# Rebalancing the WKV and router-split steps of each wave across the Vector, Scalar and GpSimd engines

A Trainium2 kernel in raw Bass, reviewed for correctness before it was run.

## The reference

~~~python
import numpy as np
import jax
import jax.numpy as jnp
def _softmax(x, axis=-1):
    return jax.nn.softmax(x, axis=axis)
def _gelu(x):
    return jax.nn.gelu(x, approximate=True)
def _silu(x):
    return jax.nn.silu(x)
def _sigmoid(x):
    return jax.nn.sigmoid(x)
def _layernorm(x, axis=-1, eps=1e-05):
    m = jnp.mean(x, axis=axis, keepdims=True)
    v = jnp.var(x, axis=axis, keepdims=True)
    return (x - m) / jnp.sqrt(v + eps)
def _scatter_add(tgt, idx, src, axis=0):
    return tgt.at[idx].add(src)
def _segment_sum(src, seg, n):
    return jax.ops.segment_sum(src, seg, n)
kernel_name = 'mk_decoder_preln_d1_seqx_r8_6ad89b'
def setup_inputs(seed: int=0):
    np.random.seed(seed)
    _w = jnp.asarray
    def _rec_inputs():
        import jax
        import jax.numpy as jnp
        _rk = jax.random.key(seed)
        x = 0.000341 + 1 * jax.random.normal(jax.random.fold_in(_rk, 1), (16, 128, 256), jnp.float32)
        _lenS = 128 - jax.random.randint(jax.random.fold_in(_rk, 7), (16,), 0, max(1, 128 // 4) + 1, jnp.int32)
        _lenS2 = 128 - jax.random.randint(jax.random.fold_in(_rk, 8), (16,), 0, max(1, 128 // 4) + 1, jnp.int32)
        _ctx_2048P = jax.random.normal(jax.random.fold_in(_rk, 11), (16, 16, 256), jnp.float32)
        _ctx_2048c = jax.random.dirichlet(jax.random.fold_in(_rk, 511), 0.3 * jnp.ones((16,), jnp.float32), (16, 128))
        _ctx_2048t = jnp.einsum('bsk,bkd->bsd', _ctx_2048c, _ctx_2048P)
        _ctx_2048t = _ctx_2048t * jax.lax.rsqrt(jnp.mean(jnp.square(_ctx_2048t)) + 1e-12) * 0.953939
        ctx_2048 = -1.47943e-05 + 1.00017 * (_ctx_2048t + 0.3 * jax.random.normal(jax.random.fold_in(_rk, 611), (16, 128, 256), jnp.float32))
        return (x, ctx_2048)
    x, ctx_2048 = _rec_inputs()
    def _L0_attn_setup():
        import jax, jax.numpy as jnp
        import numpy as np
        HID = 256
        NH = 32
        QLR = 192
        KVLR = 64
        DR = 64
        DN = 128
        DV = 128
        DQK = DN + DR
        EPS = 1e-06
        ROPE_BASE = 10000.0
        def rms_norm(x, w):
            return x * jax.lax.rsqrt(jnp.mean(x * x, axis=-1, keepdims=True) + EPS) * w
        def apply_rope(x, pos):
            d = x.shape[-1]
            inv_freq = 1.0 / ROPE_BASE ** (jnp.arange(0, d, 2, dtype=jnp.float32) / d)
            freqs = pos[:, None].astype(jnp.float32) * inv_freq
            cos = jnp.cos(freqs)[None, :, None, :]
            sin = jnp.sin(freqs)[None, :, None, :]
            x1, x2 = (x[..., :d // 2], x[..., d // 2:])
            return jnp.concatenate([x1 * cos - x2 * sin, x1 * sin + x2 * cos], axis=-1)
        key = jax.random.key(seed)
        ks = jax.random.split(key, 8)
        s = 0.02
        return {'hidden_states': jax.random.normal(ks[0], (1, 256, HID), jnp.float32), 'q_a_w': jax.random.normal(ks[1], (HID, QLR), jnp.float32) * s, 'q_a_ln_w': jnp.ones((QLR,), jnp.float32), 'q_b_w': jax.random.normal(ks[2], (QLR, NH * DQK), jnp.float32) * s, 'kv_a_w': jax.random.normal(ks[3], (HID, KVLR + DR), jnp.float32) * s, 'kv_a_ln_w': jnp.ones((KVLR,), jnp.float32), 'kv_b_w': jax.random.normal(ks[4], (KVLR, NH * (DN + DV)), jnp.float32) * s, 'o_w': jax.random.normal(ks[5], (NH * DV, HID), jnp.float32) * s}
    _L0_attn_all = _L0_attn_setup()
    _L0_attn_in = {k: v for k, v in _L0_attn_all.items() if k in ('q_a_w', 'q_a_ln_w', 'q_b_w', 'kv_a_w', 'kv_a_ln_w', 'kv_b_w', 'o_w')}
    del _L0_attn_all
    def _L0_xattn_setup():
        import jax, jax.numpy as jnp
        import numpy as np
        def _wkv(time_decay, time_first, k, v):
            w = -jnp.exp(time_decay)
            u = time_first
            B, T, C = k.shape
            aa = jnp.zeros((B, C), dtype=k.dtype)
            bb = jnp.zeros((B, C), dtype=k.dtype)
            pp = jnp.full((B, C), -1e+38, dtype=k.dtype)
            def step(carry, kv_t):
                aa, bb, pp = carry
                kt, vt = kv_t
                ww = u + kt
                q = jnp.maximum(pp, ww)
                e1 = jnp.exp(pp - q)
                e2 = jnp.exp(ww - q)
                y_t = (e1 * aa + e2 * vt) / (e1 * bb + e2)
                ww2 = pp + w
                q2 = jnp.maximum(ww2, kt)
                e1b = jnp.exp(ww2 - q2)
                e2b = jnp.exp(kt - q2)
                new_carry = (e1b * aa + e2b * vt, e1b * bb + e2b, q2)
                return (new_carry, y_t)
            ks = jnp.transpose(k, (1, 0, 2))
            vs = jnp.transpose(v, (1, 0, 2))
            _, ys = jax.lax.scan(step, (aa, bb, pp), (ks, vs))
            return jnp.transpose(ys, (1, 0, 2))
        key = jax.random.key(seed)
        k1, k2, k3, k4 = jax.random.split(key, 4)
        B, T, C = (8, 128, 256)
        return {'batch_size': B, 'seq_len': T, 'embedding_dim': C, 'time_decay': jax.random.normal(k1, (C,), dtype=jnp.float32), 'time_first': jax.random.normal(k2, (C,), dtype=jnp.float32), 'k': jax.random.normal(k3, (B, T, C), dtype=jnp.float32), 'v': jax.random.normal(k4, (B, T, C), dtype=jnp.float32)}
    _L0_xattn_all = _L0_xattn_setup()
    _L0_xattn_in = {k: v for k, v in _L0_xattn_all.items() if k in ('time_decay', 'time_first')}
    del _L0_xattn_all
    def _L0_ffn_setup():
        import jax, jax.numpy as jnp
        import numpy as np
        B, S, H = (2, 128, 256)
        E, K = (8, 2)
        F = 176
        FS = 704
        NORM_TOPK = False
        def _swiglu(x, wg, wu, wd):
            return jax.nn.silu(x @ wg) * (x @ wu) @ wd
        key = jax.random.key(seed)
        ks = jax.random.split(key, 9)
        s = 0.02
        return {'hidden_states': jax.random.normal(ks[0], (B, S, H), dtype=jnp.float32), 'Wr': jax.random.normal(ks[1], (H, E), dtype=jnp.float32) * s, 'Wg': jax.random.normal(ks[2], (E, H, F), dtype=jnp.float32) * s, 'Wu': jax.random.normal(ks[3], (E, H, F), dtype=jnp.float32) * s, 'Wd': jax.random.normal(ks[4], (E, F, H), dtype=jnp.float32) * s, 'Sg': jax.random.normal(ks[5], (H, FS), dtype=jnp.float32) * s, 'Su': jax.random.normal(ks[6], (H, FS), dtype=jnp.float32) * s, 'Sd': jax.random.normal(ks[7], (FS, H), dtype=jnp.float32) * s, 'Wsg': jax.random.normal(ks[8], (H, 1), dtype=jnp.float32) * s}
    _L0_ffn_all = _L0_ffn_setup()
    _L0_ffn_in = {k: v for k, v in _L0_ffn_all.items() if k in ('Wr', 'Wg', 'Wu', 'Wd', 'Sg', 'Su', 'Sd', 'Wsg')}
    del _L0_ffn_all
    return {'x': x, 'ctx_2048': ctx_2048, 'L0_attn_q_a_w': _L0_attn_in['q_a_w'], 'L0_attn_q_a_ln_w': _L0_attn_in['q_a_ln_w'], 'L0_attn_q_b_w': _L0_attn_in['q_b_w'], 'L0_attn_kv_a_w': _L0_attn_in['kv_a_w'], 'L0_attn_kv_a_ln_w': _L0_attn_in['kv_a_ln_w'], 'L0_attn_kv_b_w': _L0_attn_in['kv_b_w'], 'L0_attn_o_w': _L0_attn_in['o_w'], 'L0_xattn_time_decay': _L0_xattn_in['time_decay'], 'L0_xattn_time_first': _L0_xattn_in['time_first'], 'L0_ffn_Wr': _L0_ffn_in['Wr'], 'L0_ffn_Wg': _L0_ffn_in['Wg'], 'L0_ffn_Wu': _L0_ffn_in['Wu'], 'L0_ffn_Wd': _L0_ffn_in['Wd'], 'L0_ffn_Sg': _L0_ffn_in['Sg'], 'L0_ffn_Su': _L0_ffn_in['Su'], 'L0_ffn_Sd': _L0_ffn_in['Sd'], 'L0_ffn_Wsg': _L0_ffn_in['Wsg']}
def reference(x, ctx_2048, L0_attn_q_a_w, L0_attn_q_a_ln_w, L0_attn_q_b_w, L0_attn_kv_a_w, L0_attn_kv_a_ln_w, L0_attn_kv_b_w, L0_attn_o_w, L0_xattn_time_decay, L0_xattn_time_first, L0_ffn_Wr, L0_ffn_Wg, L0_ffn_Wu, L0_ffn_Wd, L0_ffn_Sg, L0_ffn_Su, L0_ffn_Sd, L0_ffn_Wsg):
    import jax
    import jax.numpy as jnp
    def _L0_attn_ref(hidden_states, q_a_w, q_a_ln_w, q_b_w, kv_a_w, kv_a_ln_w, kv_b_w, o_w):
        import jax, jax.numpy as jnp
        import numpy as np
        HID = 256
        NH = 32
        QLR = 192
        KVLR = 64
        DR = 64
        DN = 128
        DV = 128
        DQK = DN + DR
        EPS = 1e-06
        ROPE_BASE = 10000.0
        def rms_norm(x, w):
            return x * jax.lax.rsqrt(jnp.mean(x * x, axis=-1, keepdims=True) + EPS) * w
        def apply_rope(x, pos):
            d = x.shape[-1]
            inv_freq = 1.0 / ROPE_BASE ** (jnp.arange(0, d, 2, dtype=jnp.float32) / d)
            freqs = pos[:, None].astype(jnp.float32) * inv_freq
            cos = jnp.cos(freqs)[None, :, None, :]
            sin = jnp.sin(freqs)[None, :, None, :]
            x1, x2 = (x[..., :d // 2], x[..., d // 2:])
            return jnp.concatenate([x1 * cos - x2 * sin, x1 * sin + x2 * cos], axis=-1)
        B, S, _ = hidden_states.shape
        q = rms_norm(hidden_states @ q_a_w, q_a_ln_w) @ q_b_w
        q = q.reshape(B, S, NH, DQK)
        q_pass, q_rot = (q[..., :DN], q[..., DN:])
        ckv = hidden_states @ kv_a_w
        c_kv, k_rot = (ckv[..., :KVLR], ckv[..., KVLR:])
        kv = rms_norm(c_kv, kv_a_ln_w) @ kv_b_w
        kv = kv.reshape(B, S, NH, DN + DV)
        k_pass, v = (kv[..., :DN], kv[..., DN:])
        pos = jnp.arange(S)
        q_rot = apply_rope(q_rot, pos)
        k_rot = apply_rope(k_rot[:, :, None, :], pos)[:, :, 0, :]
        scale = DQK ** (-0.5)
        scores = (jnp.einsum('bqhd,bkhd->bhqk', q_pass, k_pass) + jnp.einsum('bqhd,bkd->bhqk', q_rot, k_rot)) * scale
        causal = jnp.tril(jnp.ones((S, S), dtype=bool))
        scores = jnp.where(causal[None, None], scores, jnp.finfo(scores.dtype).min)
        p = jax.nn.softmax(scores, axis=-1)
        out = jnp.einsum('bhqk,bkhd->bqhd', p, v).reshape(B, S, NH * DV)
        return out @ o_w
    def _L0_xattn_ref(batch_size, seq_len, embedding_dim, time_decay, time_first, k, v):
        import jax, jax.numpy as jnp
        import numpy as np
        def _wkv(time_decay, time_first, k, v):
            w = -jnp.exp(time_decay)
            u = time_first
            B, T, C = k.shape
            aa = jnp.zeros((B, C), dtype=k.dtype)
            bb = jnp.zeros((B, C), dtype=k.dtype)
            pp = jnp.full((B, C), -1e+38, dtype=k.dtype)
            def step(carry, kv_t):
                aa, bb, pp = carry
                kt, vt = kv_t
                ww = u + kt
                q = jnp.maximum(pp, ww)
                e1 = jnp.exp(pp - q)
                e2 = jnp.exp(ww - q)
                y_t = (e1 * aa + e2 * vt) / (e1 * bb + e2)
                ww2 = pp + w
                q2 = jnp.maximum(ww2, kt)
                e1b = jnp.exp(ww2 - q2)
                e2b = jnp.exp(kt - q2)
                new_carry = (e1b * aa + e2b * vt, e1b * bb + e2b, q2)
                return (new_carry, y_t)
            ks = jnp.transpose(k, (1, 0, 2))
            vs = jnp.transpose(v, (1, 0, 2))
            _, ys = jax.lax.scan(step, (aa, bb, pp), (ks, vs))
            return jnp.transpose(ys, (1, 0, 2))
        assert seq_len <= 128
        return _wkv(time_decay, time_first, k, v)
    def _L0_ffn_ref(hidden_states, Wr, Wg, Wu, Wd, Sg, Su, Sd, Wsg):
        import jax, jax.numpy as jnp
        import numpy as np
        B, S, H = (2, 128, 256)
        E, K = (8, 2)
        F = 176
        FS = 704
        NORM_TOPK = False
        def _swiglu(x, wg, wu, wd):
            return jax.nn.silu(x @ wg) * (x @ wu) @ wd
        b, s, h = hidden_states.shape
        x = hidden_states.reshape(-1, h)
        router_logits = x @ Wr
        probs = jax.nn.softmax(router_logits.astype(jnp.float32), axis=-1)
        routing_weights, selected = jax.lax.top_k(probs, K)
        if NORM_TOPK:
            routing_weights = routing_weights / routing_weights.sum(-1, keepdims=True)
        routing_weights = routing_weights.astype(x.dtype)
        C = jnp.einsum('tk,tke->te', routing_weights, jax.nn.one_hot(selected, E, dtype=x.dtype))
        expert_out = jax.vmap(lambda wg, wu, wd: _swiglu(x, wg, wu, wd))(Wg, Wu, Wd)
        moe_out = jnp.einsum('te,eth->th', C, expert_out)
        shared = _swiglu(x, Sg, Su, Sd)
        shared = jax.nn.sigmoid(x @ Wsg) * shared
        out = (moe_out + shared).reshape(b, s, h)
        return out
    x = x + _L0_attn_ref(_layernorm(x, axis=-1), L0_attn_q_a_w, L0_attn_q_a_ln_w, L0_attn_q_b_w, L0_attn_kv_a_w, L0_attn_kv_a_ln_w, L0_attn_kv_b_w, L0_attn_o_w)
    x = x + _L0_xattn_ref(16, 128, 256, L0_xattn_time_decay, L0_xattn_time_first, _layernorm(x, axis=-1), ctx_2048)
    x = x + _L0_ffn_ref(_layernorm(x, axis=-1), L0_ffn_Wr, L0_ffn_Wg, L0_ffn_Wu, L0_ffn_Wd, L0_ffn_Sg, L0_ffn_Su, L0_ffn_Sd, L0_ffn_Wsg)
    return x
_drawn_inputs = setup_inputs
def setup_inputs(seed=0):
    import zlib
    import numpy as np
    out = dict(_drawn_inputs(seed))
    spreads = {'L0_attn_q_a_ln_w': (1.0, 0.6), 'L0_attn_kv_a_ln_w': (1.0, 0.6)}
    factors = {'L0_attn_q_a_w': 8.0,
     'L0_attn_q_b_w': 8.0,
     'L0_ffn_Wr': 8.0,
     'L0_ffn_Wg': 8.0,
     'L0_ffn_Wu': 8.0,
     'L0_ffn_Wd': 8.0,
     'L0_ffn_Sg': 5.137,
     'L0_ffn_Su': 5.086,
     'L0_ffn_Sd': 5.099,
     'L0_ffn_Wsg': 8.0}
    for name, (base, spread) in spreads.items():
        noise = np.random.default_rng([zlib.crc32(name.encode()), seed]).standard_normal(out[name].shape)
        drawn = base * np.exp(spread * noise) if base else spread * noise
        out[name] = jnp.asarray(drawn.astype(out[name].dtype))
    for name, factor in factors.items():
        out[name] = (out[name] * factor).astype(out[name].dtype)
    return out
~~~

## The kernel before

This version passed the check below.

Parts that the change does not touch are left out, as marked.

~~~python
import concourse.bass as bass
from concourse import mybir
from contextlib import ExitStack, contextmanager
import numpy as np
F32 = mybir.dt.float32
F32R = mybir.dt.float32r
BF16 = mybir.dt.bfloat16
ALU = mybir.AluOpType
ACT = mybir.ActivationFunctionType
AX = mybir.AxisListType
B, S, D = 16, 128, 256
TOK = B * S
KT = D // 128
CH = 512
NCH = TOK // CH
BC = CH // S
NH, QLR, KVLR, DR, DN, DV = 32, 192, 64, 64, 128, 128
QR2 = QLR - 128
HG = 4
NG = NH // HG
NP = HG // 2
QUADS = NCH * BC
SCALE = float(DN + DR) ** -0.5
E, TOPK, FE, FS = 8, 2, 176, 704
FF = E * FE + FS
FT = -(-FF // 128)
NR = E + 1
NEG = -1e38
SEG = S + 1
LN_EPS, RMS_EPS = 1e-5, 1e-6
WT = 256
WB = WT // S
NW = TOK // WT
WAVES = CH // WT
SEGS = KT * WB
PARTS = 17
LINKS = 18
MCOL = 128 + 2 * QR2 + KVLR + 2 * DR
VCOL = KVLR + D
LEAD = 6
MW_SLOTS = (6, 7, 8, 10)
WO_SLOTS = (2, 3)
PIECE = 2 * FF // 4
PIECES = ([("gu", k, a, PIECE, 128) for k in range(KT) for a in range(0, 2 * FF, PIECE)]
          + [("d", 0, a, 4, 128) for a in range(0, FT - 1, 4)] + [("d", 0, FT - 1, 1, FF - 128 * (FT - 1))])
def fw(f):
    return min(128, FF - 128 * f)
class Linked:
    def __init__(self, eng, sem):
        self.eng, self.sem, self.base, self.made = eng, sem, 0, 0
    def start(self, base):
        self.base, self.made = base, 0
    def link(self, result):
        result.then_inc(self.sem, 1)
        self.made += 1
        self.eng.wait_ge(self.sem, self.base + self.made)
def decoder_program(nc, xT_d, ctx_d, td_d, tf_d, qaw_d, qaln_d, kvw_d, kvln_d, head_d, wr_d,
                    wgu_d, wd_d, rope_d, mask_d, ident_d, low_d, sel_d, out_d):
    stack = ExitStack()
    with stack:
        def sem(name):
            return stack.enter_context(nc.semaphore(name))
        def sb(ctx, name, shape, dt=F32):
            return ctx.enter_context(nc.sbuf_tensor(name, shape, dt))
        x = sb(stack, "x", [128, KT, TOK])
        ident = sb(stack, "ident", [128, 128])
        mean_w = sb(stack, "mean_w", [128, 128])
        power = sb(stack, "power", [128, WB])
        td = sb(stack, "td", [128, KT])
        tf = sb(stack, "tf", [128, KT])
        wr = sb(stack, "wr", [128, KT, NR])
        low = sb(stack, "low", [128, E, E])
        ps = stack.enter_context(nc.psum_tensor("ps", [128, 8, CH], F32))
        xw = sb(stack, "xw", [128, KT, WT])
        sqw = sb(stack, "sqw", [128, KT, WT])
        stat = sb(stack, "stat", [128, WB])
        rinv = sb(stack, "rinv", [128, WB])
        v = sb(stack, "v", [128, SEGS, S])
        wdec = sb(stack, "wdec", [128, SEGS, SEG])
        kp, pp, e1b, e2b, g, aa, bb = (sb(stack, n, [128, SEGS, SEG]) for n in
                                       ("kp", "pp", "e1b", "e2b", "g", "aa", "bb"))
        qq, e1, e2 = (sb(stack, n, [128, SEGS, S]) for n in ("qq", "e1", "e2"))
        lg = sb(stack, "lg", [128, WB, NR])
        pr = sb(stack, "pr", [128, WB, E])
        rt = sb(stack, "rt", [128, 2, WB])
        gt, eq = (sb(stack, n, [128, WB, E, E]) for n in ("gt", "eq"))
        rank = sb(stack, "rank", [128, WB, E])
        cw = sb(stack, "cw", [128, WB, NR])
        cwp = sb(stack, "cwp", [128, WB, 2 * NR], F32R)
        att = ExitStack()
        maskf = sb(att, "maskf", [128, S])
# ... lines 92 to 132 left out
        sel = sb(ffn, "sel", [2 * NR, FT * 128], F32R)
        hh = sb(ffn, "hh", [128, KT, 2 * CH], F32R)
        hl = sb(ffn, "hl", [128, KT, 2 * CH], F32R)
        cT = sb(ffn, "cT", [2 * NR, 2 * CH], F32R)
        staging = ExitStack()
# ... lines 138 to 144 left out
        ffn.close()
        x_in = [sem(f"x_in{t}") for t in range(NCH)]
        w_in, const_in, raw_m_in, raw_v_in, v_in, sel_in, out_done = (sem(n) for n in (
            "w_in", "const_in", "raw_m_in", "raw_v_in", "v_in", "sel_in", "out_done"))
        stage_in = [sem("stage_in0"), sem("stage_in1")]
        const_set = sem("const_set")
        cast_set = sem("cast_set")
        pmean_done, pxc_done, psq_done, pvar_done, psd_done, pxn_done = (sem(n) for n in (
            "pmean_done", "pxc_done", "psq_done", "pvar_done", "psd_done", "pxn_done"))
        qproj_done, qsq_done, qsum_done, qsd_done, qn_done = (sem(n) for n in (
            "qproj_done", "qsq_done", "qsum_done", "qsd_done", "qn_done"))
        kvproj_done, kvsq_done, kvsum_done, kvsd_done, ckn_done, ckvT_done, ckv_set, keys_done = (
            sem(n) for n in ("kvproj_done", "kvsq_done", "kvsum_done", "kvsd_done", "ckn_done",
                             "ckvT_done", "ckv_set", "keys_done"))
        prep_chain = sem("prep_chain")
        mw_done, mwh_set, mwl_set, rot_set, wo_done, woh_set, wol_set = (sem(n) for n in (
            "mw_done", "mwh_set", "mwl_set", "rot_set", "wo_done", "woh_set", "wol_set"))
        qp_done, qs_set, qu_set, qcos_set, q_set = (sem(n) for n in (
            "qp_done", "qs_set", "qu_set", "qcos_set", "q_set"))
        s_done, max_done, p_done, pT_done, pT_set, pv_done, o_done, oT_done, oTh_set, oTl_set = (
            sem(n) for n in ("s_done", "max_done", "p_done", "pT_done", "pT_set", "pv_done",
                             "o_done", "oT_done", "oTh_set", "oTl_set"))
        rsum_set, y_done, y_added = sem("rsum_set"), sem("y_done"), sem("y_added")
        piece_h, piece_l, sel_set = sem("piece_h"), sem("piece_l"), sem("sel_set")
        decay_exp, wkv_ready = sem("decay_exp"), sem("wkv_ready")
        mean_done, xc_done, sq_done, var_done, stat_set, rinv_set, r_done, xn_done = (sem(n) for n in (
            "mean_done", "xc_done", "sq_done", "var_done", "stat_set", "rinv_set", "r_done", "xn_done"))
        (pp_set, d1_set, d2_set, d3_set, d4_set, e1b_set, e2b_set, e1_set, e2_set, g_set, states_set, e2v_set,
         e1a_set, n_set, wkv_done) = (
            sem(n) for n in ("pp_set", "d1_set", "d2_set", "d3_set", "d4_set", "e1b_set", "e2b_set", "e1_set",
                             "e2_set", "g_set", "states_set", "e2v_set", "e1a_set", "n_set", "wkv_done"))
        hh_set, hl_set, logit_done, lmax_set, lexp_set, cw_set, cT_done, cT_set = (sem(n) for n in (
            "hh_set", "hl_set", "logit_done", "lmax_set", "lexp_set", "cw_set", "cT_done", "cT_set"))
        primed = (gate_done, up_done, share_done, tanh_done, gated_done, mix_done, prod_done, acth_set, actl_set,
                  down_done, z_added) = [
            sem(n) for n in ("gate_done", "up_done", "share_done", "tanh_done", "gated_done", "mix_done",
                             "prod_done", "acth_set", "actl_set", "down_done", "z_added")]
        primed_set = sem("primed_set")
        wave_chain = sem("wave_chain")
        S_BANK, PT_BANK, PV_BANK, OT_BANK, Q_BANK, Y_BANK = 0, 2, 3, 4, 5, 6
        WO_BANK, MW_BANK = Y_BANK, Y_BANK + 1
        G_BANK, U_BANK, C_BANK, Z_BANK, W_BANK = 0, 2, 4, 5, 7
        def bank(i):
            return ps[:, i, :]
        def toks(t):
            return bass.ds(t * CH, CH)
        def f32(ap):
            return ap.bitcast(F32)
# ... lines 193 to 196 left out
        def wtoks(w):
            return bass.ds(w * WT, WT)
        def held(w):
            return bass.ds((w % (2 * WAVES)) * WT, WT)
        def over_k(ap):
# ... lines 202 to 218 left out
        def piece(n):
            kind, k, a, w, rows = PIECES[n]
            if kind == "gu":
                return stage[:, n % 2, 0:w], wguh[:, k, a:a + w], wgul[:, k, a:a + w]
            return (stage[0:rows, n % 2, 0:w * D], *(t[0:rows, a:a + w, :].rearrange("p f n -> p (f n)")
                                                     for t in (wdh, wdl)))
        block = stack.enter_context(nc.Block())
        @block.sync
        def _(sp):
# ... lines 228 to 232 left out
            for dst, src in ((ident[:, :], ident_d), (maskf[:, :], mask_d), (td[:, :], td_d),
                             (tf[:, :], tf_d), (wr[:, :, :], wr_d),
                             (low[:, :, :], low_d)):
                sp.dma_start(dst, src).then_inc(const_in, 16)
# ... lines 237 to 258 left out
            for n in range(len(PIECES)):
                if n >= 2:
                    sp.wait_ge(piece_l, n - 1)
                kind, k, a, w, rows = PIECES[n]
                if kind == "gu":
                    src, dst = wgu_d[128 * k:128 * k + 128, a:a + w], stage[:, n % 2, 0:w]
                else:
                    src = wd_d[128 * a:128 * a + rows * w, :].rearrange("(f p) n -> p f n", p=rows)
                    dst = stage[0:rows, n % 2, 0:w * D].rearrange("p (f n) -> p f n", n=D)
                sp.dma_start(dst, src).then_inc(stage_in[n % 2], 16)
            for w in range(1, WAVES):
# ... lines 270 to 282 left out
        def _(pool):
# ... lines 284 to 293 left out
            def rot_parts(head, j):
                pool.wait_ge(mwh_set, head + 1)
                pool.tensor_tensor(mwl[:, j, :, KVLR:], rotated(j), f32(mwh[:, j, :, KVLR:]), ALU.subtract
                                   ).then_inc(rot_set, 1)
            def times_sine(job):
                pool.wait_ge(qs_set, job + 1)
                now(pool, q_set, job)
                pool.tensor_tensor(by_b(qu[:, :]), by_b(qs[:, :]), over_b(rope[:, 1, :]), ALU.mult
                                   ).then_inc(qu_set, 1)
            for j in range(HG):
# ... lines 304 to 308 left out
                    if k + LEAD < QUADS or not last:
                        times_sine(QUADS * gi + k + LEAD)
                    if k in MW_SLOTS and not last:
                        j = MW_SLOTS.index(k)
                        rot_parts(HG * gi + HG + j, j)
            over_groups(pool, pool_group)
            def inverse_deviation(w, i):
                pool.wait_ge(stat_set, 2 * w + i + 1)
                pool.tensor_tensor(rinv[:, :], stat[:, :], power[:, :], ALU.pow).then_inc(rinv_set, 1)
            def pool_part(w, part):
                if part in (1, 12):
                    inverse_deviation(w, part // 12)
                elif part == 3:
                    before, after = pp[:, :, 0:S], pp[:, :, 1:]
                    pool.wait_ge(pp_set, w + 1)
                    pool.tensor_tensor(e1b[:, :, 1:], before, after, ALU.subtract).then_inc(d1_set, 1)
                    pool.tensor_tensor(e2b[:, :, 1:], kp[:, :, 1:], after, ALU.subtract).then_inc(d2_set, 1)
                elif part == 5:
                    pool.wait_ge(v_in, 16 * (w + 1))
                    pool.wait_ge(e2b_set, w + 1)
                    pool.tensor_tensor(g[:, :, 1:], e2b[:, :, 1:], v[:, :, :], ALU.mult).then_inc(g_set, 1)
                elif part == 7:
                    pool.wait_ge(e2_set, w + 1)
                    pool.wait_ge(g_set, w + 1)
                    pool.tensor_tensor(v[:, :, :], e2[:, :, :], v[:, :, :], ALU.mult).then_inc(e2v_set, 1)
                    pool.wait_ge(e1_set, w + 1)
                    pool.wait_ge(states_set, w + 1)
                    pool.tensor_tensor(g[:, :, 1:], e1[:, :, :], aa[:, :, 0:S], ALU.mult).then_inc(e1a_set, 1)
                elif part == 8:
                    pool.wait_ge(e1a_set, w + 1)
                    pool.tensor_tensor(g[:, :, 1:], g[:, :, 1:], v[:, :, :], ALU.add).then_inc(n_set, 1)
            def low_piece(n):
                raw, hi, lo = piece(n)
                pool.wait_ge(piece_h, n + 1)
                pool.tensor_tensor(lo, raw, f32(hi), ALU.subtract).then_inc(piece_l, 1)
            for w in range(WAVES):
                for part in range(PARTS):
                    pool_part(w, part)
                    if w * PARTS + part < len(PIECES):
                        low_piece(w * PARTS + part)
            def pool_chunk(c, waves):
                for f in range(FT):
                    w, n = fw(f), FT * c + f + 1
                    if waves:
                        pool_part(*wave_part(c, 2 * f))
                    pool.wait_ge(acth_set, n + 1)
                    pool.tensor_tensor(actl[0:w, f % 3, :], act_t[0:w, f % 2, :], f32(acth[0:w, f % 3, :]),
                                       ALU.subtract).then_inc(actl_set, 1)
                    if waves:
                        pool_part(*wave_part(c, 2 * f + 1))
            over_chunks(pool, pool_chunk)
        @block.vector
        def _(dve):
            linked = Linked(dve, prep_chain)
            link = linked.link
            dve.wait_ge(decay_exp, 1)
            link(dve.tensor_scalar(td[:, :], td[:, :], -1.0, None, ALU.mult))
            link(dve.memset(wdec[:, :, :], 0.0))
            for k in range(KT):
                real = wdec[:, WB * k:WB * (k + 1), 1:]
                dve.tensor_scalar(real, real, td[:, k:k + 1], None, ALU.add)
            dve.memset(wdec[:, :, 0:1], NEG)
            dve.memset(kp[:, :, 0:1], NEG)
            dve.memset(e1b[:, :, 0:1], 0.0)
            dve.memset(e2b[:, :, 0:1], 0.0)
            link(dve.memset(g[:, :, 0:1], 0.0))
            dve.sem_inc(wkv_ready, 1)
            for t in range(NCH):
                dve.wait_ge(pmean_done, t + 1)
                dve.tensor_tensor(xc[:, :, toks(t)], x[:, :, toks(t)], over_k(bank(t)), ALU.subtract
                                  ).then_inc(pxc_done, 1)
            for t in range(NCH):
                dve.wait_ge(psd_done, t + 1)
                now(dve, pxn_done, t)
                link(dve.reciprocal(rs[:, :], sd[:, toks(t)]))
                dve.tensor_tensor(xc[:, :, toks(t)], xc[:, :, toks(t)], over_k(rs[:, :]), ALU.mult
                                  ).then_inc(pxn_done, 1)
            dve.wait_ge(w_in, 16 * 5)
            for t in range(NCH):
# ... lines 388 to 390 left out
                link(dve.reciprocal(rs[:, :], sd[:, toks(t)]))
                link(dve.scalar_tensor_tensor(pt1[:, :], bank(b0), lnw[:, 0:1], rs[:, :], ALU.mult, ALU.mult))
                link(dve.tensor_copy(qn1h[:, toks(t)], pt1[:, :]))
                link(dve.tensor_tensor(qn1l[:, toks(t)], pt1[:, :], f32(qn1h[:, toks(t)]), ALU.subtract))
                link(dve.scalar_tensor_tensor(pt1[:, :], bank(b0 + 1), lnw[:, 1:2], rs[:, :], ALU.mult, ALU.mult))
                link(dve.tensor_copy(qn2[:, toks(t)], pt1[:, :]))
                link(dve.tensor_tensor(qn2[QR2:, toks(t)], pt1[QR2:, :], f32(qn2[QR2:, toks(t)]), ALU.subtract
                                       ))
                dve.sem_inc(qn_done, 1)
            for t in range(NCH):
# ... lines 401 to 406 left out
                link(dve.scalar_tensor_tensor(xc[0:KVLR, 0, toks(t)], lat, lnw[0:KVLR, 2:3], rs[0:KVLR, :],
                                              ALU.mult, ALU.mult))
                dve.sem_inc(ckn_done, 1)
                dve.tensor_scalar(ka[0:KVLR, toks(t)], xc[0:KVLR, 0, toks(t)], SCALE, None, ALU.mult)
                link(dve.tensor_tensor(by_b(pt1[KVLR:, :]), by_b(rot), over_b(rope[KVLR:, 2, :]), ALU.mult))
                link(dve.tensor_tensor(by_b(rs[KVLR:, :]), by_b(swp), over_b(rope[KVLR:, 3, :]), ALU.mult))
                link(dve.tensor_tensor(ka[KVLR:, toks(t)], pt1[KVLR:, :], rs[KVLR:, :], ALU.add))
                dve.sem_inc(keys_done, 1)
                dve.wait_ge(ckvT_done, t + 1)
# ... lines 416 to 418 left out
            def mw_low(head, j):
                dve.wait_ge(mwh_set, head + 1)
                dve.tensor_tensor(mwl[:, j, :, 0:KVLR],
                                  bank(MW_BANK)[:, 0:2 * KVLR].rearrange("p (a c) -> p a c", a=2),
                                  f32(mwh[:, j, :, 0:KVLR]), ALU.subtract).then_inc(mwl_set, 1)
            def wo_low(pair, j):
                dve.wait_ge(woh_set, pair + 1)
                dve.tensor_tensor(wol[:, j, :], bank(WO_BANK)[:, 0:D], f32(woh[:, j, :]), ALU.subtract
                                  ).then_inc(wol_set, 1)
            def take_query(job, m):
                par = m // HG % 2
                dve.wait_ge(qs_set, job + 1)
                now(dve, s_done, HG * (m // HG) - HG + job - m)
                dve.tensor_tensor(by_b(qa[:, par, m % HG, :]), by_b(bank(Q_BANK)), over_b(rope[:, 0, :]), ALU.mult
                                  ).then_inc(qcos_set, 1)
            def add_sine(job, m):
                part = qa[KVLR:, m // HG % 2, m % HG, :]
                dve.wait_ge(qu_set, job + 1)
                dve.wait_ge(qcos_set, job + 1)
                dve.tensor_tensor(part, part, qu[KVLR:, :], ALU.add).then_inc(q_set, 1)
            def negative_max(n, m):
                dve.wait_ge(s_done, n + 1)
                now(dve, p_done, n - 1)
                dve.tensor_reduce(nmax[:, m % 2, :],
                                  bank(S_BANK + m % 2).rearrange("p (h k) -> p h k", h=HG),
                                  AX.X, ALU.max, negate=True).then_inc(max_done, 1)
            def normalise(n):
                pv = bank(PV_BANK)[:, 0:HG * (KVLR + 1)].rearrange("p (h c) -> p h c", h=HG)
# ... lines 447 to 450 left out
                dve.tensor_tensor(o[:, :, :], pv[:, :, 0:KVLR],
                                  rsum[:, :].unsqueeze(2).to_broadcast([128, HG, KVLR]), ALU.mult
                                  ).then_inc(o_done, 1)
            def outputs_low(n, m):
                par, b = m // BC % 2, m % BC
                dve.wait_ge(oTh_set, n + 1)
                dve.tensor_tensor(oTl[:, par, :, b * S:b * S + S],
                                  bank(OT_BANK)[:, 0:NP * S].rearrange("p (a s) -> p a s", a=NP),
                                  f32(oTh[:, par, :, b * S:b * S + S]), ALU.subtract).then_inc(oTl_set, 1)
            def add_outputs(it, c):
                for m in range(KT):
                    dve.wait_ge(y_done, KT * it + m + 1)
                    dve.tensor_tensor(x[:, m, toks(c)], x[:, m, toks(c)], bank(Y_BANK + m), ALU.add
                                      ).then_inc(y_added, 1)
            for j in range(HG):
# ... lines 466 to 495 left out
            add_outputs(NG * NCH - 1, NCH - 1)
            wave = Linked(dve, wave_chain)
            def flat(a):
                return a[:, :, :].rearrange("p a b -> p (a b)")
            def ktile(a, k):
                return a[:, WB * k:WB * (k + 1), :]
            def over_e(ap):
                return ap.unsqueeze(2).to_broadcast([128, WB, E])
            def center(w, i):
                dve.wait_ge(mean_done, 2 * w + i + 1)
                dve.tensor_tensor(xw[:, :, :], x[:, :, wtoks(w)], over_k(bank(W_BANK)[:, 0:WT]), ALU.subtract
                                  ).then_inc(xc_done, 1)
            def variance(w, i):
                dve.wait_ge(var_done, 2 * w + i + 1)
                dve.tensor_scalar(stat[:, :], bank(W_BANK)[:, 0:WB], LN_EPS, None, ALU.add).then_inc(stat_set, 1)
            def running_maximum(w):
                dve.wait_ge(r_done, 2 * w + 1)
                for k in range(KT):
                    last = dve.tensor_tensor(ktile(kp, k)[:, :, 1:], by_b(xw[:, k, :]), by_b(bank(W_BANK)[:, 0:WT]),
                                             ALU.mult)
                wave.link(last)
                dve.tensor_tensor_scan(flat(pp), flat(wdec), flat(kp), NEG, ALU.add, ALU.max).then_inc(pp_set, 1)
            def output_maximum(w):
                dve.wait_ge(pp_set, w + 1)
                for k in range(KT):
                    last = dve.scalar_tensor_tensor(ktile(qq, k), ktile(kp, k)[:, :, 1:], tf[:, k:k + 1],
                                                    ktile(pp, k)[:, :, 0:S], ALU.add, ALU.max)
                wave.link(last)
                dve.tensor_tensor(e1[:, :, :], pp[:, :, 0:S], qq[:, :, :], ALU.subtract).then_inc(d3_set, 1)
            def new_key_exponent():
                for k in range(KT):
                    last = dve.scalar_tensor_tensor(ktile(e2, k), ktile(kp, k)[:, :, 1:], tf[:, k:k + 1],
                                                    ktile(qq, k), ALU.add, ALU.subtract)
                last.then_inc(d4_set, 1)
            def states(w):
                dve.wait_ge(e1b_set, w + 1)
                dve.wait_ge(e2b_set, w + 1)
                dve.tensor_tensor_scan(flat(bb), flat(e1b), flat(e2b), 0.0, ALU.mult, ALU.add)
                dve.wait_ge(g_set, w + 1)
                dve.tensor_tensor_scan(flat(aa), flat(e1b), flat(g), 0.0, ALU.mult, ALU.add).then_inc(states_set, 1)
            def denominator(w):
                dve.wait_ge(e1_set, w + 1)
                dve.wait_ge(states_set, w + 1)
                wave.link(dve.tensor_tensor(qq[:, :, :], e1[:, :, :], bb[:, :, 0:S], ALU.mult))
                dve.wait_ge(e2_set, w + 1)
                wave.link(dve.tensor_tensor(qq[:, :, :], qq[:, :, :], e2[:, :, :], ALU.add))
            def add_wkv(w):
                dve.wait_ge(n_set, w + 1)
                wave.link(dve.tensor_tensor(e1[:, :, :], g[:, :, 1:], qq[:, :, :], ALU.mult))
                for k in range(KT):
                    xs = by_b(x[:, k, wtoks(w)])
                    last = dve.tensor_tensor(xs, xs, ktile(e1, k), ALU.add)
                last.then_inc(wkv_done, 1)
            def logits(w):
                dve.wait_ge(hh_set, w + 1)
                dve.tensor_tensor(hl[:, :, held(w)], xw[:, :, :], f32(hh[:, :, held(w)]), ALU.subtract
                                  ).then_inc(hl_set, 1)
                dve.wait_ge(logit_done, w + 1)
                wave.link(dve.tensor_copy(lg[:, :, :],
                                          bank(W_BANK)[:, 0:WB * NR].rearrange("p (b e) -> p b e", e=NR)))
                wave.link(dve.tensor_reduce(rt[:, 0, :], lg[:, :, 0:E], AX.X, ALU.max))
                dve.tensor_tensor(pr[:, :, :], lg[:, :, 0:E], over_e(rt[:, 0, :]), ALU.subtract).then_inc(lmax_set, 1)
            def choose(w):
                dve.wait_ge(lexp_set, w + 1)
                wave.link(dve.tensor_reduce(rt[:, 1, :], pr[:, :, :], AX.X, ALU.add))
                wave.link(dve.reciprocal(rt[:, 1, :], rt[:, 1, :]))
                wave.link(dve.tensor_tensor(pr[:, :, :], pr[:, :, :], over_e(rt[:, 1, :]), ALU.mult))
                other = pr[:, :, :].unsqueeze(2).to_broadcast([128, WB, E, E])
                own = pr[:, :, :].unsqueeze(3).to_broadcast([128, WB, E, E])
                dve.tensor_tensor(gt[:, :, :, :], other, own, ALU.is_gt)
                wave.link(dve.tensor_tensor(eq[:, :, :, :], other, own, ALU.is_equal))
                wave.link(dve.tensor_tensor(eq[:, :, :, :], eq[:, :, :, :],
                                            low[:, :, :].unsqueeze(1).to_broadcast([128, WB, E, E]), ALU.mult))
                wave.link(dve.tensor_tensor(gt[:, :, :, :], gt[:, :, :, :], eq[:, :, :, :], ALU.add))
                dve.tensor_scalar(cw[:, :, E], lg[:, :, E], 1.0, None, ALU.add)
                wave.link(dve.tensor_reduce(rank[:, :, :], gt[:, :, :, :], AX.X, ALU.add))
                dve.scalar_tensor_tensor(cw[:, :, 0:E], rank[:, :, :], TOPK - 0.5, pr[:, :, :], ALU.is_lt, ALU.mult)
                wave.link(dve.reciprocal(cw[:, :, E], cw[:, :, E]))
                wave.link(dve.tensor_copy(cwp[:, :, 0:NR], cw[:, :, :]))
                dve.tensor_tensor(cwp[:, :, NR:], cw[:, :, :], f32(cwp[:, :, 0:NR]), ALU.subtract).then_inc(cw_set, 1)
            def dve_part(w, part):
                if part == 0:
                    wave.start(LINKS * w)
                if part in (0, 11):
                    center(w, part // 11)
                elif part in (1, 12):
                    variance(w, part // 12)
                elif part == 2:
                    running_maximum(w)
                elif part == 4:
                    output_maximum(w)
                elif part == 5:
                    new_key_exponent()
                elif part == 6:
                    states(w)
                elif part == 7:
                    denominator(w)
                elif part in (8, 9):
                    half = ktile(qq, part - 8)
                    wave.link(dve.reciprocal(half, half))
                elif part == 10:
                    add_wkv(w)
                elif part == 13:
                    dve.wait_ge(r_done, 2 * w + 2)
                    dve.tensor_tensor(xw[:, :, :], xw[:, :, :], over_k(bank(W_BANK)[:, 0:WT]), ALU.mult
                                      ).then_inc(xn_done, 1)
                elif part == 14:
                    logits(w)
                elif part == 15:
                    choose(w)
                    assert wave.made == LINKS, wave.made
            for w in range(WAVES):
                for part in range(PARTS):
                    dve_part(w, part)
            dve.wait_ge(sel_in, 16)
            dve.tensor_copy(sel[:, :], selraw[:, :]).then_inc(sel_set, 1)
            def dve_chunk(c, waves):
                for f in range(FT):
                    w, n, free = fw(f), FT * c + f + 1, FT * c + max(f - 1, 0) + 1
                    part = act_t[0:w, f % 2, :]
                    dve.wait_ge(tanh_done, n + 1)
                    dve.wait_ge(actl_set, free)
                    dve.scalar_tensor_tensor(part, act_s[0:w, f % 2, :], 1.0, bank(G_BANK + f % 2)[0:w, :],
                                             ALU.add, ALU.mult).then_inc(gated_done, 1)
                    if waves:
                        dve_part(*wave_part(c, 2 * f))
                    dve.wait_ge(up_done, n + 1)
                    dve.wait_ge(gated_done, n + 1)
                    dve.tensor_tensor(part, part, bank(U_BANK + f % 2)[0:w, :], ALU.mult).then_inc(mix_done, 1)
                    dve.wait_ge(share_done, n + 1)
                    dve.wait_ge(mix_done, n + 1)
                    dve.scalar_tensor_tensor(part, part, 0.5, bank(C_BANK)[0:w, :], ALU.mult, ALU.mult
                                             ).then_inc(prod_done, 1)
                    if waves:
                        dve_part(*wave_part(c, 2 * f + 1))
                dve.wait_ge(down_done, FT * (c + 1) + 1)
                for m in range(KT):
                    dve.tensor_tensor(x[:, m, toks(c)], x[:, m, toks(c)], bank(Z_BANK + m), ALU.add
                                      ).then_inc(z_added, 1)
            over_chunks(dve, dve_chunk)
        @block.scalar
        def _(act):
# ... lines 638 to 645 left out
            for t in range(NCH):
                act.wait_ge(pvar_done, t + 1)
                act.activation(sd[:, toks(t)], bank(4 + t), ACT.Sqrt, bias=eps[:, 0:1]).then_inc(psd_done, 1)
            for t in range(NCH):
                b0 = 4 * (t % 2)
# ... lines 651 to 654 left out
                act.wait_ge(pxn_done, t + 1)
                act.activation(sd[:, toks(t)], bank(b0 + 2), ACT.Sqrt, bias=eps[:, 1:2]).then_inc(qsd_done, 1)
            for t in range(NCH):
                b0 = 4 * (t % 2)
# ... lines 659 to 661 left out
                act.wait_ge(qn_done, t + 1)
                act.activation(sd[0:KVLR, toks(t)], bank(b0 + 2)[0:KVLR, :], ACT.Sqrt, bias=eps[0:KVLR, 1:2]
                               ).then_inc(kvsd_done, 1)
            def mw_high(head, j, freed):
# ... lines 666 to 674 left out
            def exponentials(n, m):
                act.wait_ge(max_done, n + 1)
                now(act, pT_done, n - 1)
                for hd in range(HG):
                    last = act.activation(p[:, m % 2, hd, :], bank(S_BANK + m % 2)[:, hd * S:hd * S + S], ACT.Exp,
                                          bias=nmax[:, m % 2, hd:hd + 1])
                last.then_inc(p_done, 1)
            def probs_out(n):
# ... lines 683 to 713 left out
                        swap_halves(n + LEAD)
                    if k in WO_SLOTS:
                        j = WO_SLOTS.index(k)
                        wo_high(NP * gi + j, j, KT * NCH * gi)
                    if k in MW_SLOTS and not last:
                        j = MW_SLOTS.index(k)
                        mw_high(HG * gi + HG + j, j, QUADS * gi + QUADS - HG + j + 1)
            over_groups(act, act_group)
            outputs_high(NG * QUADS - 1, QUADS - 1, NG * NCH - 1)
            def square(w, i):
                act.wait_ge(xc_done, 2 * w + i + 1)
                act.activation(sqw[:, :, :], xw[:, :, :], ACT.Square).then_inc(sq_done, 1)
            def exp_of(a, ready, done, w):
                act.wait_ge(ready, w + 1)
                act.activation(a, a, ACT.Exp).then_inc(done, 1)
            def act_part(w, part):
                if part in (0, 11):
                    square(w, part // 11)
                elif part == 4:
                    act.wait_ge(d1_set, w + 1)
                    for k in range(KT):
                        a = e1b[:, WB * k:WB * (k + 1), 1:]
                        last = act.activation(a, a, ACT.Exp, bias=td[:, k:k + 1])
                    last.then_inc(e1b_set, 1)
                    exp_of(e2b[:, :, 1:], d2_set, e2b_set, w)
                elif part == 5:
                    exp_of(e1[:, :, :], d3_set, e1_set, w)
                elif part == 6:
                    exp_of(e2[:, :, :], d4_set, e2_set, w)
                elif part == 13:
                    act.wait_ge(xn_done, w + 1)
                    act.activation(hh[:, :, held(w)], xw[:, :, :], ACT.Copy).then_inc(hh_set, 1)
                elif part == 14:
                    act.wait_ge(lmax_set, w + 1)
                    act.activation(pr[:, :, :], pr[:, :, :], ACT.Exp)
                    act.activation(lg[:, :, E], lg[:, :, E], ACT.Exp, scale=-1.0).then_inc(lexp_set, 1)
                elif part == 16:
                    act.wait_ge(cT_done, w + 1)
                    act.activation(cT[:, held(w)], bank(W_BANK)[0:2 * NR, 0:WT], ACT.Copy).then_inc(cT_set, 1)
            def high_piece(n):
                raw, hi, _ = piece(n)
                act.wait_ge(stage_in[n % 2], 16 * (n // 2 + 1))
                act.activation(hi, raw, ACT.Copy).then_inc(piece_h, 1)
            act.wait_ge(wkv_ready, 1)
            for w in range(WAVES):
                for part in range(PARTS):
# ... lines 760 to 762 left out
            def act_chunk(c, waves):
                for f in range(FT):
                    w, n, free = fw(f), FT * c + f + 1, FT * c + max(f - 1, 0) + 1
                    act.wait_ge(gate_done, n + 1)
                    act.wait_ge(gated_done, free)
                    act.activation(act_s[0:w, f % 2, :], bank(G_BANK + f % 2)[0:w, :], ACT.Tanh, scale=0.5
                                   ).then_inc(tanh_done, 1)
                    if waves:
                        act_part(*wave_part(c, 2 * f))
                    act.wait_ge(down_done, FT * c + max(f - 2, 0) + 1)
                    act.wait_ge(prod_done, n + 1)
                    act.activation(acth[0:w, f % 3, :], act_t[0:w, f % 2, :], ACT.Copy).then_inc(acth_set, 1)
# ... lines 775 to 778 left out
        def _(pe):
# ... lines 780 to 1010 left out
            def banks_free(n, f):
                pe.wait_ge(mix_done, n - f + max(f - 1, 0))
            def pe_chunk(c, waves):
                for f in range(FT):
                    w, n = fw(f), FT * c + f + 1
                    if f == 0:
                        pe.wait_ge(hl_set, WAVES * (c + 1))
                    if f < FT - 1:
                        banks_free(n, f)
# ... lines 1020 to 1055 left out
def kernel(x, ctx_2048, L0_attn_q_a_w, L0_attn_q_a_ln_w, L0_attn_q_b_w, L0_attn_kv_a_w, L0_attn_kv_a_ln_w,
# ... lines 1057 to 1094 left out
    for name, a in given:
        a = np.ascontiguousarray(a)
        arrays["in_" + name] = a
        args.append(nc.dram_tensor("in_" + name, a.shape, mybir.dt.from_np(a.dtype), kind="ExternalInput").ap())
    args.append(nc.dram_tensor("out", (128, KT, TOK), F32, kind="ExternalOutput").ap())
# ... lines 1100 to 1103 left out
~~~

## The change

The change shortens the Vector engine's share of each 256-token wave. The Scalar engine now forms `k + u` into `e2`, and GpSimd takes the two exponent subtractions and the low part `hl` of the normalised activations. The Vector engine keeps one maximum, the two state scans (now in separate parts) and the denominator, which no longer waits for the numerator state. New semaphores `kp_set`, `ww_set` and `qmax_set` carry the hand-offs, and `LINKS` falls to 17.

~~~diff
--- before.py
+++ after.py
@@ -33,9 +33,9 @@
 NW = TOK // WT
 WAVES = CH // WT
 SEGS = KT * WB
 PARTS = 17
-LINKS = 18
+LINKS = 17
 MCOL = 128 + 2 * QR2 + KVLR + 2 * DR
 VCOL = KVLR + D
 LEAD = 6
 MW_SLOTS = (6, 7, 8, 10)
@@ -168,11 +168,11 @@
         piece_h, piece_l, sel_set = sem("piece_h"), sem("piece_l"), sem("sel_set")
         decay_exp, wkv_ready = sem("decay_exp"), sem("wkv_ready")
         mean_done, xc_done, sq_done, var_done, stat_set, rinv_set, r_done, xn_done = (sem(n) for n in (
             "mean_done", "xc_done", "sq_done", "var_done", "stat_set", "rinv_set", "r_done", "xn_done"))
-        (pp_set, d1_set, d2_set, d3_set, d4_set, e1b_set, e2b_set, e1_set, e2_set, g_set, states_set, e2v_set,
+        (kp_set, ww_set, pp_set, qmax_set, d1_set, d2_set, d3_set, d4_set, e1b_set, e2b_set, e1_set, e2_set, g_set, states_set, e2v_set,
          e1a_set, n_set, wkv_done) = (
-            sem(n) for n in ("pp_set", "d1_set", "d2_set", "d3_set", "d4_set", "e1b_set", "e2b_set", "e1_set",
+            sem(n) for n in ("kp_set", "ww_set", "pp_set", "qmax_set", "d1_set", "d2_set", "d3_set", "d4_set", "e1b_set", "e2b_set", "e1_set",
                              "e2_set", "g_set", "states_set", "e2v_set", "e1a_set", "n_set", "wkv_done"))
         hh_set, hl_set, logit_done, lmax_set, lexp_set, cw_set, cT_done, cT_set = (sem(n) for n in (
             "hh_set", "hl_set", "logit_done", "lmax_set", "lexp_set", "cw_set", "cT_done", "cT_set"))
         primed = (gate_done, up_done, share_done, tanh_done, gated_done, mix_done, prod_done, acth_set, actl_set,
@@ -323,21 +323,30 @@
                     pool.wait_ge(pp_set, w + 1)
                     pool.tensor_tensor(e1b[:, :, 1:], before, after, ALU.subtract).then_inc(d1_set, 1)
                     pool.tensor_tensor(e2b[:, :, 1:], kp[:, :, 1:], after, ALU.subtract).then_inc(d2_set, 1)
                 elif part == 5:
+                    pool.wait_ge(qmax_set, w + 1)
+                    pool.tensor_tensor(e1[:, :, :], pp[:, :, 0:S], qq[:, :, :], ALU.subtract).then_inc(d3_set, 1)
+                    pool.tensor_tensor(e2[:, :, :], e2[:, :, :], qq[:, :, :], ALU.subtract).then_inc(d4_set, 1)
+                elif part == 6:
                     pool.wait_ge(v_in, 16 * (w + 1))
                     pool.wait_ge(e2b_set, w + 1)
                     pool.tensor_tensor(g[:, :, 1:], e2b[:, :, 1:], v[:, :, :], ALU.mult).then_inc(g_set, 1)
                 elif part == 7:
                     pool.wait_ge(e2_set, w + 1)
                     pool.wait_ge(g_set, w + 1)
                     pool.tensor_tensor(v[:, :, :], e2[:, :, :], v[:, :, :], ALU.mult).then_inc(e2v_set, 1)
+                elif part == 8:
                     pool.wait_ge(e1_set, w + 1)
                     pool.wait_ge(states_set, w + 1)
                     pool.tensor_tensor(g[:, :, 1:], e1[:, :, :], aa[:, :, 0:S], ALU.mult).then_inc(e1a_set, 1)
-                elif part == 8:
+                elif part == 9:
                     pool.wait_ge(e1a_set, w + 1)
                     pool.tensor_tensor(g[:, :, 1:], g[:, :, 1:], v[:, :, :], ALU.add).then_inc(n_set, 1)
+                elif part == 14:
+                    pool.wait_ge(hh_set, w + 1)
+                    pool.tensor_tensor(hl[:, :, held(w)], xw[:, :, :], f32(hh[:, :, held(w)]), ALU.subtract
+                                       ).then_inc(hl_set, 1)
             def low_piece(n):
                 raw, hi, lo = piece(n)
                 pool.wait_ge(piece_h, n + 1)
                 pool.tensor_tensor(lo, raw, f32(hi), ALU.subtract).then_inc(piece_l, 1)
@@ -512,33 +521,26 @@
                 dve.wait_ge(r_done, 2 * w + 1)
                 for k in range(KT):
                     last = dve.tensor_tensor(ktile(kp, k)[:, :, 1:], by_b(xw[:, k, :]), by_b(bank(W_BANK)[:, 0:WT]),
                                              ALU.mult)
-                wave.link(last)
+                last.then_inc(kp_set, 1)
+                dve.wait_ge(kp_set, w + 1)
                 dve.tensor_tensor_scan(flat(pp), flat(wdec), flat(kp), NEG, ALU.add, ALU.max).then_inc(pp_set, 1)
             def output_maximum(w):
+                dve.wait_ge(ww_set, w + 1)
                 dve.wait_ge(pp_set, w + 1)
-                for k in range(KT):
-                    last = dve.scalar_tensor_tensor(ktile(qq, k), ktile(kp, k)[:, :, 1:], tf[:, k:k + 1],
-                                                    ktile(pp, k)[:, :, 0:S], ALU.add, ALU.max)
-                wave.link(last)
-                dve.tensor_tensor(e1[:, :, :], pp[:, :, 0:S], qq[:, :, :], ALU.subtract).then_inc(d3_set, 1)
-            def new_key_exponent():
-                for k in range(KT):
-                    last = dve.scalar_tensor_tensor(ktile(e2, k), ktile(kp, k)[:, :, 1:], tf[:, k:k + 1],
-                                                    ktile(qq, k), ALU.add, ALU.subtract)
-                last.then_inc(d4_set, 1)
-            def states(w):
+                dve.tensor_tensor(qq[:, :, :], e2[:, :, :], pp[:, :, 0:S], ALU.max).then_inc(qmax_set, 1)
+            def denominator_state(w):
                 dve.wait_ge(e1b_set, w + 1)
                 dve.wait_ge(e2b_set, w + 1)
-                dve.tensor_tensor_scan(flat(bb), flat(e1b), flat(e2b), 0.0, ALU.mult, ALU.add)
+                wave.link(dve.tensor_tensor_scan(flat(bb), flat(e1b), flat(e2b), 0.0, ALU.mult, ALU.add))
+            def numerator_state(w):
                 dve.wait_ge(g_set, w + 1)
                 dve.tensor_tensor_scan(flat(aa), flat(e1b), flat(g), 0.0, ALU.mult, ALU.add).then_inc(states_set, 1)
             def denominator(w):
                 dve.wait_ge(e1_set, w + 1)
-                dve.wait_ge(states_set, w + 1)
+                dve.wait_ge(e2_set, w + 1)
                 wave.link(dve.tensor_tensor(qq[:, :, :], e1[:, :, :], bb[:, :, 0:S], ALU.mult))
-                dve.wait_ge(e2_set, w + 1)
                 wave.link(dve.tensor_tensor(qq[:, :, :], qq[:, :, :], e2[:, :, :], ALU.add))
             def add_wkv(w):
                 dve.wait_ge(n_set, w + 1)
                 wave.link(dve.tensor_tensor(e1[:, :, :], g[:, :, 1:], qq[:, :, :], ALU.mult))
@@ -546,11 +548,8 @@
                     xs = by_b(x[:, k, wtoks(w)])
                     last = dve.tensor_tensor(xs, xs, ktile(e1, k), ALU.add)
                 last.then_inc(wkv_done, 1)
             def logits(w):
-                dve.wait_ge(hh_set, w + 1)
-                dve.tensor_tensor(hl[:, :, held(w)], xw[:, :, :], f32(hh[:, :, held(w)]), ALU.subtract
-                                  ).then_inc(hl_set, 1)
                 dve.wait_ge(logit_done, w + 1)
                 wave.link(dve.tensor_copy(lg[:, :, :],
                                           bank(W_BANK)[:, 0:WB * NR].rearrange("p (b e) -> p b e", e=NR)))
                 wave.link(dve.tensor_reduce(rt[:, 0, :], lg[:, :, 0:E], AX.X, ALU.max))
@@ -584,13 +583,12 @@
                     running_maximum(w)
                 elif part == 4:
                     output_maximum(w)
                 elif part == 5:
-                    new_key_exponent()
-                elif part == 6:
-                    states(w)
+                    denominator_state(w)
                 elif part == 7:
                     denominator(w)
+                    numerator_state(w)
                 elif part in (8, 9):
                     half = ktile(qq, part - 8)
                     wave.link(dve.reciprocal(half, half))
                 elif part == 10:
@@ -728,18 +726,23 @@
                 act.activation(a, a, ACT.Exp).then_inc(done, 1)
             def act_part(w, part):
                 if part in (0, 11):
                     square(w, part // 11)
+                elif part == 3:
+                    act.wait_ge(kp_set, w + 1)
+                    for k in range(KT):
+                        rows = slice(WB * k, WB * (k + 1))
+                        last = act.activation(e2[:, rows, :], kp[:, rows, 1:], ACT.Identity, bias=tf[:, k:k + 1])
+                    last.then_inc(ww_set, 1)
                 elif part == 4:
                     act.wait_ge(d1_set, w + 1)
                     for k in range(KT):
                         a = e1b[:, WB * k:WB * (k + 1), 1:]
                         last = act.activation(a, a, ACT.Exp, bias=td[:, k:k + 1])
                     last.then_inc(e1b_set, 1)
                     exp_of(e2b[:, :, 1:], d2_set, e2b_set, w)
-                elif part == 5:
+                elif part == 6:
                     exp_of(e1[:, :, :], d3_set, e1_set, w)
-                elif part == 6:
                     exp_of(e2[:, :, :], d4_set, e2_set, w)
                 elif part == 13:
                     act.wait_ge(xn_done, w + 1)
                     act.activation(hh[:, :, held(w)], xw[:, :, :], ACT.Copy).then_inc(hh_set, 1)
~~~

## The check

The check is the build for the chip, then a run in the instruction-level simulator with its race detector on. The run must end, and the outputs must be finite and agree with the reference within bounds. The ways it can end:

A. it passes
B. a data race: two accesses to the same memory (SBUF, PSUM or DRAM) that nothing orders, a PSUM bank conflict among them
C. a semaphore race: a wait that different increments can meet, or an increment or clear that is not ordered with a wait and can change what the wait sees
D. deadlock or hang: instructions wait on each other for ever, whether the build finds the cycle, the simulator stops, or the run times out
E. NaN or inf turns up in an output or on the way
F. wrong values: finite, but they differ from the reference by more than the check allows
G. a read of memory that was never written or still holds another tile's data, or an access out of bounds
H. the build refuses the kernel: no space, an operand or instruction that the hardware rules do not allow, or a check of the builder such as low-precision accumulation
I. the chip stops the program with an error

## The review, before the run

The trace covers 8 waves: two run alone in the prologue, and six are interleaved with FFN chunks.

**Link count.** The links are `denominator_state` 1, `denominator` 2, reciprocals 2, `add_wkv` 1, `logits` 2 and `choose` 9. That makes 17, so `assert wave.made == LINKS` and `wave.start(LINKS * w)` agree. Each new semaphore has one producer and one increment per wave, against waits of `w + 1`.

**e2.** The order is Scalar write (`ww_set`), Vector max (`qmax_set`), GpSimd subtract (`d4_set`), Scalar exp (`e2_set`), then reads by GpSimd and Vector. The next wave's Identity write waits for `kp_set`. The Vector engine raises that only after its linked `qq + e2` and after `n_set`, which follows GpSimd's `e2 * v`. Safe.

**qq.** GpSimd reads it for `e1` and `e2`. `denominator` waits for both `e1_set` and `e2_set` before overwriting it. Safe.

**e1.** GpSimd now writes it after `qmax_set`, which follows the previous wave's `add_wkv` on the Vector engine. Safe.

**kp, pp, e1b, e2b.** The Vector engine waits for `ww_set`, `e1b_set`, `e2b_set` and `e1_set` before the next wave rewrites them. Safe.

**aa, bb, g.** `bb` is linked before use. `aa` is published by `states_set`, and GpSimd overwrites `g` only after that. The next `g` write follows `e2b_set`, hence the linked `g * qq`. Safe.

**tf.** The Scalar engine now reads it. Vector's earlier reads appear to have been ordered through `decay_exp`, so the Scalar engine probably already holds the constants wait. That line is hidden.

**Deadlock.** Every moved wait looks to an earlier part, except GpSimd part 14 → PE start of the next chunk. The chunk operations between the parts keep that order. No cycle was found.

**Numerics.** `(k + u)`, max and subtract round as before. Identity with a bias is plain arithmetic. GpSimd touches no PSUM in the moved work.

**xw, the least trusted place.** Previously the Vector engine computed `hl` itself, and its own linked waits in `logits` and `choose` protected `xw` from its next `center`. Now GpSimd reads it: `pool.tensor_tensor(hl[:, :, held(w)], xw[:, :, :], ...)` at part 14. The next writer is the Vector engine at part 0 of wave `w + 1`: `dve.tensor_tensor(xw[:, :, :], x[:, :, wtoks(w)], ...)`. That write waits only for `mean_done`. The Trainium skill's "Trainium Architecture — The Big Picture" says the engines synchronise only through semaphores, so a path from `hl_set` to that write must exist.

- The Vector engine never waits for `hl_set`, and its `hh_set` wait was deleted too. The Scalar read of `xw` is still covered, because `lexp_set` follows it in Scalar order.
- `logit_done` would cover GpSimd only if the PE logits matmul waited for `hl_set`. `wr` is a single F32 tensor with no split, which suggests that the logits read F32 `xw` after `xn_done`.
- The visible PE wait, `if f == 0: pe.wait_ge(hl_set, WAVES * (c + 1))`, would be redundant if the logits already waited for it.
- That chunk-start wait orders wave 1 before wave 2, 3 before 4, and 5 before 6. It does not order wave 0 before wave 1, both in the prologue.
- `PIECES` has 13 entries, so `low_piece` ends at slot 12 and gives no edge after GpSimd's slot 14.
- Inside a chunk, wave 2's `hl` is at slot 14, between `actl(6)` and `actl(7)`. `center` of wave 3 is at slot 17 in step 8, where `gated(8)` needs only `actl(6)`. A PE `down(7)` before slot 17 might close that case, but nothing similar exists in the prologue.

In time, the long `choose` chain probably lets GpSimd finish first, so values would likely be right. A detector that follows semaphore ordering would still report the unordered read and write of `xw`. The remaining doubt is the hidden PE logits code.

Chances: A 0.20, B 0.71, C 0.02, D 0.03, E 0.005, F 0.015, G 0.005, H 0.01, I 0.005.

Forecast: B

## The result

The version failed with a data race.

~~~text
RaceCondition: Single-core race (core 0)
WRITE(xw) without proper synchronization with prior op READ(xw) which is Pool instruction #197, but this WRITE is only synchronized with Pool instructions through #195.
Prior Instruction I-447 :  PL TensorTensor wait:S[hh_set]>=1 out=[dt.float32r@hl_set:[[2048, 128], [1024, 2], [1, 256]]] in=[dt.float32@xw_set:[[512, 128], [1, 512]], dt.float32@hh_set:[[2048, 128], [1024, 2], [1, 256]]] op=AluOpType.subtract  update:S[hl_set]++1
Current Instruction I-1860 : DVE TensorTensor wait:S[mean_done]>=3 out=[dt.float32@xw_set:[[512, 128], [1, 512]]] in=[dt.float32@x_set+256:[[4096, 128], [2048, 2], [1, 256]], dt.float32@ps_set+3584:[[4096, 128], [0, 2], [1, 256]]] op=AluOpType.subtract  update:S[xc_done]++1
~~~

## The repair

A later version passed the same check. Against the failing version:

~~~diff
--- before.py
+++ after.py
@@ -505,18 +505,19 @@
             add_outputs(NG * NCH - 1, NCH - 1)
             wave = Linked(dve, wave_chain)
             def flat(a):
                 return a[:, :, :].rearrange("p a b -> p (a b)")
             def ktile(a, k):
                 return a[:, WB * k:WB * (k + 1), :]
             def over_e(ap):
                 return ap.unsqueeze(2).to_broadcast([128, WB, E])
             def center(w, i):
+                now(dve, hl_set, w)
                 dve.wait_ge(mean_done, 2 * w + i + 1)
                 dve.tensor_tensor(xw[:, :, :], x[:, :, wtoks(w)], over_k(bank(W_BANK)[:, 0:WT]), ALU.subtract
                                   ).then_inc(xc_done, 1)
             def variance(w, i):
                 dve.wait_ge(var_done, 2 * w + i + 1)
                 dve.tensor_scalar(stat[:, :], bank(W_BANK)[:, 0:WB], LN_EPS, None, ALU.add).then_inc(stat_set, 1)
             def running_maximum(w):
                 dve.wait_ge(r_done, 2 * w + 1)
                 for k in range(KT):
~~~

## Why

**The fault.** The change moved the subtraction that forms `hl` from the Vector engine to GpSimd part 14: `pool.tensor_tensor(hl[:, :, held(w)], xw[:, :, :], f32(hh[:, :, held(w)]), ALU.subtract`. That instruction reads `xw`. The next writer of `xw` is `center` of the following wave, on the Vector engine: `dve.tensor_tensor(xw[:, :, :], x[:, :, wtoks(w)], ...)`.

In the old kernel both instructions stood in the Vector stream, the read in `logits` and the write in the next `center`, and the linked waits in `logits` and `choose` between them covered the read, so no further semaphore was needed between them. After the move they stand on two engines. `hl_set` is still raised, but `center` waits only for `mean_done`.

**Reading the message.** The write waits for `mean_done` >= 3. From `2 * w + i + 1` that is `w` = 1, `i` = 0, the first centring of wave 1. The read waits for `hh_set` >= 1, so it belongs to wave 0. Both waves run in the prologue.

The Pool numbers fit the code. After GpSimd part 12 of wave 0 come `low_piece(12)`, the last of 13 pieces, and then the `hl` subtraction of part 14. If #197 is that subtraction, #196 is `low_piece(12)` and #195 is the second `inverse_deviation`. The Vector engine is ordered behind #195 through `dve.wait_ge(r_done, 2 * w + 2)`, presumably by way of the PE. Nothing orders it behind the two that follow. The mapping of numbers to lines is an inference from the stream order.

The message also settles a point that the hidden PE code left open. The Vector engine waits for `logit_done` in wave 0 before it reaches wave 1. Had the logits matmuls waited for `hl_set`, the write would have been ordered behind #197. It was not.

**The repair.** One line does it: `now(dve, hl_set, w)` at the head of `center`. For wave 1 it asks for `hl_set` to reach 1, which is GpSimd's wave 0 increment. For wave `w` it asks for `w` increments, one for each earlier wave, so every earlier read of `xw` by GpSimd is finished. In wave 0 the count is 0 and there is nothing to wait for. At `i` = 1 the count was already met at `i` = 0.

The other Vector write to `xw`, in part 13, belongs to the same wave and comes before that wave's `hl` read, so it needs no new wait. The repair is a cure: the wait is placed on the reader's completion, ahead of the overwrite. The repair contains no other change, so `LINKS`, the new WKV semaphores and the moved exponent work have nothing to do with the race. They passed unchanged in the later version.

**Not settled.** The body of `now` is left out above; its uses, such as `now(dve, pxn_done, t)` from `t` = 0, suit a wait for that many increments. The message reports one race, so it does not show whether other wave pairs, such as 2 and 3 inside an FFN chunk, also lacked an order. The added wait covers them all.

## On a chip

Nothing in the failing version makes wave 1's `center` wait for wave 0's `hl` read, as the message shows, and the architecture page of the Trainium skill says that engines run in parallel and synchronise only through semaphores, so a late GpSimd read could take wave 1's centred values into wave 0's `hl` and give wrong numbers silently. The `logits` and `choose` steps lie between on the Vector engine, so GpSimd would probably finish first; how often it would not is not shown by any run.

## The review in hindsight

The forecast was right, and it named the buffer, both instructions and the wave pair. The deciding step was: "Now GpSimd reads it" set against "That write waits only for `mean_done`", followed by a search for any path from `hl_set` to the write.

That search was sound. It found that the chunk-start wait on the PE does not stand between waves 0 and 1, and that the pieces end at slot 12, before the `hl` subtraction. The latter matches the message, which stops two Pool instructions short.

The logits matmuls were the open point, because their code is left out. The review inferred from the unsplit F32 `wr` and from `if f == 0: pe.wait_ge(hl_set, WAVES * (c + 1))`, which would otherwise be redundant, that they do not wait for `hl_set`, and the message bears that out. No real flaw shows: the accesses that it listed as safe stayed unchanged in the version that passed.

## What to carry to other kernels

When an instruction moves to another engine, list every buffer that it reads as well as what it writes, and find the next writer of each. The old engine's own waits on its later instructions may have been the only protection, and after the move they no longer cover the read. A semaphore that the moved instruction raises does not hold the next writer back unless that writer, an earlier instruction on its engine, or something they wait for, waits on it. Check every pair of successive trips, starting with the pair that has the fewest waits between them, here the prologue waves, since a wait elsewhere in the loop may not reach it.
